# A change to a kernel

A Trainium2 kernel in raw Bass. Each change is traced through the code before it is run; then its result is given, and at the end why.

## The inputs

From the reference program:

~~~python
kernel_name = 'mk_flamingo_gated_d1_seqx_r4_4e9aef'
~~~

The reference program's inputs, by name, type and shape:

~~~text
x: float32 [8, 256, 256]
ctx_1024: float32 [8, 256, 256]
g_xattn: float32 [1]
g_ffn: float32 [1]
L0_xattn_Wq: float32 [256, 256]
L0_xattn_bq: float32 [256]
L0_xattn_Wk: float32 [256, 256]
L0_xattn_bk: float32 [256]
L0_xattn_Wv: float32 [256, 256]
L0_xattn_bv: float32 [256]
L0_xattn_Wo: float32 [256, 256]
L0_xattn_bo: float32 [256]
L0_ffn_cn_w1: float32 [256, 256]
L0_ffn_cn_b1: float32 [256]
L0_ffn_cn_w2: float32 [256, 128]
L0_ffn_cn_b2: float32 [128]
L0_ffn_cn_w3: float32 [128, 64]
L0_ffn_cn_b3: float32 [64]
L0_ffn_cn_w4: float32 [64, 1]
L0_ffn_cn_b4: float32 [1]
L0_ffn_gc_w1: float32 [256, 128]
L0_ffn_gc_b1: float32 [128]
L0_ffn_gc_w2: float32 [128, 64]
L0_ffn_gc_b2: float32 [64]
L0_ffn_gc_w3: float32 [64, 1]
L0_ffn_gc_b3: float32 [1]
L0_ffn_adaptive_range: float32 [1]
~~~

## The kernel

This version passes the check below. Parts that the changes do not touch are left out, as marked.

~~~python
import concourse.bass as bass
from concourse import mybir
from contextlib import ExitStack
FP32 = mybir.dt.float32
F32R = mybir.dt.float32r
ALU = mybir.AluOpType
ACT = mybir.ActivationFunctionType
AX = mybir.AxisListType
P = 128
B, S, D = 8, 256, 256
H = 16
DK = D // H
C = D // P
TC = S // P
HC = H // C
G = H // 4
SLOT = 32
# ... lines 18 to 23 stand in the diff
MAX_STORED = 16 * C
CYCLES = 3
# ... lines 26 to 28 left out
N2 = 2 * S
# ... lines 30 to 33 left out
class At:
    def __init__(self, base):
        self.base, self.u, self.ring = base, base % 2, base % RING
    def n(self):
        return self.base
    def back(self, n):
        return At(self.base - n)
    def count(self, per, more):
        return per * self.base + more
    def count_of_parity(self, per):
        return per * (self.base // 2 + 1)
    def count_stacked(self, o):
        uses = self.base // RING
        return STACKED * (uses + 1) + (16 * uses if o == 0 else 0)
class Step:
    def __init__(self, base):
        self.base = base
    def batch(self, stage):
        lag = STAGES.index(stage)
        if not 0 <= self.base - lag < B:
            return None
        return At(self.base - lag)
# ... lines 56 to 58 left out
def build(nc, x, ctx_in, g_xattn, g_ffn, wq, bq, wk, bk, wv, bv, wo, bo,
          w1, b1, w2, b2, w3, b3, w4, b4, gw1, gb1, gw2, gb2, gw3, gb3, arange, out):
    with ExitStack() as stack:
        def sb(name, shape, dt=FP32):
            return stack.enter_context(nc.sbuf_tensor(name, shape, dt))
        def sem(name):
            return stack.enter_context(nc.semaphore(name))
# ... lines 66 to 69 left out
        k_st = [place(f"k_st{u}", 2 * u + 1, [P, HC, S], F32R) for u in range(RING)]
# ... lines 71 to 74 left out
        ident = sb("ident", [P, P])
        ones = sb("ones", [P, P])
# ... lines 77 to 79 left out
        wkv_hi, wkv_lo = (sb(f"wkv_{part}", [P, 2, C, D], F32R) for part in ("hi", "lo"))
        wqo = sb("wqo", [P, 2, C, D])
# ... lines 82 to 91 left out
        bqk = sb("bqk", [P, 2, C])
        bv_col = sb("bv_col", [P, C])
# ... lines 94 to 107 left out
        x_t = sb("x_t", [P, C, S])
# ... lines 109 to 112 left out
        ct_hi, ct_lo = (sb(f"ct_{part}", [P, 2, C, S], F32R) for part in ("hi", "lo"))
        q_hi = sb("q_hi", [P, 2, C, S], F32R)
        q_lo = sb("q_lo", [P, 2, C, S], F32R)
        k_hi = sb("k_hi", [P, 2, C, S], F32R)
        k_lo = sb("k_lo", [P, 2, C, S], F32R)
# ... lines 118 to 123 left out
        o_n = sb("o_n", [P, TC, D])
        x_b = sb("x_b", [P, TC, D])
        x2n = sb("x2n", [P, TC, D])
# ... lines 127 to 130 left out
        x2 = sb("x2", [P, B, TC, D])
# ... lines 132 to 160 left out
        bank = [stack.enter_context(nc.psum_tensor(f"bank{i}", [P, 512], FP32)) for i in range(8)]
        st_bank, s1_bank, pv_bank, misc = bank[0:2], bank[2:4], bank[4], bank[5:8]
# ... lines 163 to 173 left out
        sem_of = {n: sem(n) for n in names}
        x_loaded = [sem(f"x_loaded{n}") for n in range(B)]
        c_loaded = [sem(f"c_loaded{u}") for u in range(2)]
        stacked = [[sem(f"stacked{u}{o}") for o in range(C)] for u in range(RING)]
        max_stored = [sem(f"max_stored{half}") for half in range(2)]
        weight_in = [sem(f"weight_in{i}") for i in range(4)]
        k_ones = [sem(f"k_ones{u}") for u in range(RING)]
# ... lines 181 to 186 stand in the diff
         prep_done, gates_ready, w4_zeroed, ones_done, v_zeroed, v_ones, aggr_done, rstd_added, rstd_done, xn_done,
         c_tp_ready, ct_hi_done, x_tp_ready, x_t_copied,
         k_ready, k_hi_done, k_lo_done, q_ready, q_hi_done, q_lo_done, v_ready, v_done,
# ... lines 190 to 193 left out
         x_hi_done, x_parts_done, uv_ready, uv_done, mixed_done, xr_done, tw_done, gl_ready, gl_done, base_done,
          signs_done, w_lo_done, ct_lo_done, bv_repeated, wo_bv_ready, wo_bv_added, out_scaled, coefficients_done, w1_split) = [sem_of[n] for n in names]
# ... lines 196 to 201 left out
        def bank_of(use):
            return next(m for m in range(3) if any(u[0] == use for u in USES[m]))
        def free_bank(pe, st, use):
            m = bank_of(use)
            order = USES[m]
            i = [u[0] for u in order].index(use)
            for back in range(1, 3 * len(order)):
                name, stage, signal, per, more = order[(i - back) % len(order)]
                at = Step(st.base + (i - back) // len(order)).batch(stage)
                if at is not None:
                    pe.wait_ge(signal, at.count(per, more))
                    break
# ... lines 214 to 219 stand in the diff
            return misc[2] if n < TP else uv_bank[n % 2]
        weight_bank = [pv_bank, misc[0], pv_bank, misc[0]]
        def weight_columns(part, w):
            return part[:, w // 2, :, :].rearrange("p c n -> p (c n)")
# ... lines 224 to 230 left out
        def _(sp):
            def load(at):
                sp.dma_start(x_in[:, at.n(), :, :],
                             x[at.n(), :, :].rearrange("(t p) d -> p t d", p=P)).then_inc(x_loaded[at.base], 16)
                if at.base >= 2:
                    sp.wait_ge(c_tp_ready, at.back(2).count(1, 1))
                sp.dma_start(c_in[:, at.u, :, :],
                             ctx_in[at.n(), :, :].rearrange("(t p) d -> p t d", p=P)).then_inc(c_loaded[at.u], 16)
            def stack_part(at, stack, i, part, o):
                sp.dma_start(stack[at.ring][i:P:PARTS, o * HC // 2:(o + 1) * HC // 2, :].bitcast(FP32),
                             part[:, at.u, o, :].bitcast(FP32)).then_inc(stacked[at.ring][o], 16)
            def stack_queries(at, blocks):
                if 0 in blocks:
                    if at.base < RING:
                        sp.wait_ge(q_zeroed[at.ring], 1)
                    else:
# ... lines 247 to 268 stand in the diff
                sp.wait_ge(max_t_copied, at.count(2, half + 1))
                for i in range(2):
                    sp.dma_start(q_st[at.ring][MAX_ROWS[i]:P:GROUP_ROWS, half * (HC // 2):(half + 1) * (HC // 2), :].bitcast(FP32),
                                 max_t[half][i * HC * TC:(i + 1) * HC * TC, :].bitcast(FP32)).then_inc(max_stored[half], 16)
            load(At(0))
            for i, bias in enumerate((bq, bk)):
                for c in range(C):
                    sp.dma_start(bqk[:, i, c:c + 1], bias.rearrange("(o h c r a) -> o c r h a", o=C, c=C, r=DK, a=1)[c],
                                 allow_slow_non_contiguous=True).then_inc(bias_in, 16)
            for c in range(C):
                sp.dma_start(bv_col[:, c:c + 1], bv[c * P:(c + 1) * P].rearrange("(p a) -> p a", a=1),
                             allow_slow_non_contiguous=True).then_inc(bias_in, 16)
            load(At(1))
            for w, i in ((wv, 2), (wo, 3)):
                sp.dma_start(w_raw[:, i, :, :], w.rearrange("(c p) i -> p c i", p=P)).then_inc(weight_in[i], 16)
            def load_params():
                sp.dma_start(w1_sb[:, :, :], w1.rearrange("(c p) i -> p c i", p=P)).then_inc(params_in, 16)
                sp.dma_start(w2_sb[:, :, :], w2.rearrange("(c p) i -> p c i", p=P)).then_inc(params_in, 16)
                sp.dma_start(w3_sb[:, :], w3).then_inc(params_in, 16)
                sp.dma_start(gw1_sb[:, :, :], gw1.rearrange("(c p) i -> p c i", p=P)).then_inc(params_in, 16)
                sp.dma_start(gw2_sb[:, :], gw2).then_inc(params_in, 16)
# ... lines 290 to 293 left out
            def step(st):
# ... lines 295 to 298 left out
                if st.base == 1:
                    stack_queries(At(1), (0,))
                    stack_keys(At(1), (0,))
                    store_max(b, 0)
# ... lines 303 to 305 left out
                if a:
                    if a.base + 2 < B:
# ... lines 308 to 326 stand in the diff
            pool.wait_ge(ident_done, 1)
            nc.gpsimd.affine_select(out=ident[:, :], in_=ident[:, :], compare_op=ALU.not_equal, fill=1.0,
# ... lines 329 to 331 left out
            pool.wait_ge(half_neg_done, 2)
            nc.gpsimd.memset(q_st[0][:, :, :].bitcast(FP32), 0.0).then_inc(q_zeroed[0], 1)
# ... lines 334 to 346 stand in the diff
                nc.gpsimd.memset(w4_col[:, :], 0.0).then_inc(w4_zeroed, 1)
                pool.wait_ge(w4_zeroed, 1)
# ... lines 349 to 366 left out
            def scale_of(mean_var, aggr_done, sums, dst, at, added, done):
# ... lines 368 to 370 left out
                nc.gpsimd.tensor_tensor(dst, sums[:, :], half_neg[:, :], ALU.pow).then_inc(done, 1)
# ... lines 372 to 382 left out
            def residual(d):
# ... lines 384 to 386 left out
                for t in range(TC):
                    nc.gpsimd.tensor_tensor(x_b[:, t, :], x_in[:, d.n(), t, :], bo_bc[:, :], ALU.add).then_inc(xb_done, 1)
# ... lines 389 to 399 left out
            def unfold(b):
# ... lines 401 to 406 left out
                for to, of, factor in ((0, 2, 1.0), (1, 3, -1.0), (2, 0, -1.0), (3, 1, 1.0)):
                    last = nc.gpsimd.tensor_scalar(tw[:, b, :, to * Q:(to + 1) * Q], xr[:, b, :, of * Q:(of + 1) * Q],
                                                   factor, None, ALU.mult)
                last.then_inc(tw_done, 1)
            def step(st):
                a, d = st.batch("A"), st.batch("D")
                if d:
                    residual(d)
# ... lines 415 to 420 stand in the diff
                    normalize_input(n)
                if d:
# ... lines 423 to 435 stand in the diff
            unfold(1)
            output_scale(last)
# ... lines 438 to 443 left out
            nc.gpsimd.tensor_scalar(tw[:, b, t, :], tw[:, b, t, :], factor(b, 2, t), None, ALU.mult).then_inc(part_scaled, 1)
            pool.wait_ge(part_scaled, 2)
            nc.gpsimd.tensor_tensor(x2[:, b, t, :], x2[:, b, t, :], tw[:, b, t, :], ALU.add).then_inc(finished[b][t], 1)
        @block.tensor
        def _(pe):
            pe.wait_ge(ident_done, 2)
# ... lines 450 to 458 stand in the diff
                                                   w_raw[:, w, co, ci * P:(ci + 1) * P], ident[:, :])
                last.then_inc(w_tp_ready, 1)
            def transposes(psum, src, ready):
                for c in range(C):
                    for t in range(TC):
                        last = nc.tensor.transpose(psum[:, c * S + t * P:c * S + (t + 1) * P],
                                                   src[:, t, c * P:(c + 1) * P], ident[:, :])
                last.then_inc(ready, 1)
            def product(psum, pairs):
                for i, (lhs_t, rhs) in enumerate(pairs):
                    last = nc.tensor.matmul(psum, lhs_t, rhs, start=(i == 0), stop=(i == len(pairs) - 1))
                return last
            def times_kv(src, w):
                return [(s_part[:, ci, :], w_part[:, w, ci, :]) for s_part, w_part in
# ... lines 473 to 482 stand in the diff
                for t in range(TC):
                    last = product(psum[:, t * D:(t + 1) * D], [(src[:, t * P:(t + 1) * P], w) for src, w in pairs])
                last.then_inc(ready, 1)
            def max_product(b, j, i, t):
                psum = max_psum(b, j, i)
# ... lines 488 to 491 left out
            def exp_product(c, j, e, i):
                g, t = j // 2, j % 2
                rows = slice(e * GROUP_ROWS, (e + 1) * GROUP_ROWS)
                return nc.tensor.matmul(st_bank[e][:, i * S:(i + 1) * S],
                                        k_st[c.ring][rows, 2 * g + i, t * P:(t + 1) * P], q_st[c.ring][rows, 2 * g + i, :],
                                        start=True, stop=True)
            def max_bank_free(b, j, n):
                if b.base > 0:
# ... lines 500 to 505 stand in the diff
                else:
                    pe.wait_ge(s1_maxed, 16)
            def scores(b, c, j):
                if b and j % 4 == 0:
                    pe.wait_ge(stacked[b.ring][j // 4], b.count_stacked(j // 4))
# ... lines 511 to 549 left out
            def transpose_max(st, at, half, use):
                pe.wait_ge(max_parts_done, at.count(2, half + 1))
                psum = free_bank(pe, st, use)
                if use == "max0" and at.base == B - 1:
                    pe.wait_ge(v_done, B - 1)
                    psum = max_bank(at, use)
                nc.tensor.transpose(psum[0:2 * HC * TC, 0:P],
                                    max_parts[:, half, :, :, :, :].bitcast(FP32).rearrange("p a c h t -> p (a c h t)"),
                                    ident[:, :]).then_inc(max_tp_ready, 1)
            def transpose_outputs(st, d, half):
                pe.wait_ge(o_t_copied, d.count(2, half + 1))
                psum = free_bank(pe, st, "o_a" if half == 0 else "o_b")
# ... lines 562 to 586 left out
            def layer1(n):
                p = n % PAIRS
                if n < PAIRS:
                    pe.wait_ge(uv_done, TP * (p + 1))
                    src = lambda k: uv[p][k]
                else:
                    pe.wait_ge(mixed_done, n - PAIRS + 1)
                    src = lambda k: mixed[:, p, k, :]
# ... lines 595 to 619 left out
            def layer4(n):
# ... lines 621 to 626 left out
                    last = nc.tensor.matmul(l4_bank[:, 2 * t:2 * t + 2], h3[n % 2][:, t * P:(t + 1) * P], w4_col[:, :],
                                            start=True, stop=True)
# ... lines 629 to 635 stand in the diff
                pe.wait_ge(c_loaded[a.u], a.count_of_parity(16))
                transposes(free_bank(pe, st, "c_t"), c_in[:, a.u, :, :], c_tp_ready)
# ... lines 638 to 652 stand in the diff
                psum = free_bank(pe, st, "v") if t == 0 else misc[bank_of("v")]
                project_row(psum, times_kv((ct_hi[:, b.u, :, :], ct_lo[:, b.u, :, :]), 1), v_ready, t)
            def transpose_normed(st, d):
                pe.wait_ge(o_normed, d.count(2, 2))
                transposes(free_bank(pe, st, "o_nt"), o_n, o_nt_ready)
# ... lines 658 to 665 left out
            def step(st):
                a, b, c, d, e = (st.batch(x) for x in STAGES)
                a = a if st.base >= 2 else None
                for j in range(8):
                    scores(b, c, j)
                    if j == 0 and d:
                        times_value_pair(d, 6)
                    if j in (2, 4, 6) and c:
# ... lines 674 to 680 stand in the diff
                            if d.base == 0:
                                pe.wait_ge(wo_bv_added, 1)
# ... lines 683 to 689 stand in the diff
                            transpose_outputs(st, d, 1)
                        if st.base == LAST:
                            transpose_state(st, e)
                    if j == 2 and a:
                        project_q(st, a)
                    if j == 3:
                        if d:
                            transpose_normed(st, d)
                        if a:
                            project_k(st, a)
                    if j == 4:
                        if b:
                            transpose_max(st, b, 0, "max0")
                    if j == 5 and d:
# ... lines 704 to 710 stand in the diff
                        products(0, j - 2)
                    if st.base == LAST and 1 <= j < 1 + TP:
# ... lines 713 to 717 left out
            for _ in range(WARM):
                nc.tensor.transpose(misc[1][:, 0:P], ident[:, :], ident[:, :])
            transpose_weight(0, weight_bank[0])
# ... lines 721 to 735 stand in the diff
            transpose_outputs(tail, last, 0)
# ... lines 737 to 784 left out
        def _(act):
# ... lines 786 to 788 left out
            def copy_weight(i, psum):
                w = W_ORDER[i]
                act.wait_ge(w_tp_ready, i + 1)
                nc.scalar.copy(weight_columns(wkv_hi if w in (1, 2) else wqo, w), psum[:, :]).then_inc(w_t_copied, 1)
            def split_hi(p):
                act.wait_ge(state_ready, 2 * (2 * p + 2))
                if p < 2:
                    for last in (B - 3, B - 2, B - 1):
                        for o in range(C):
                            act.wait_ge(stacked[last % RING][o], At(last).count_stacked(o))
                else:
                    act.wait_ge(uv_ready, TP * (p - 1))
                for ci in range(C):
                    nc.scalar.copy(x_hi[p % 2][ci], state[:, 2 * p:2 * p + 2, ci, :]).then_inc(x_hi_done, 1)
# ... lines 803 to 814 stand in the diff
                    act.wait_ge(l1_ready, 2 * n + co + 1)
                    if co == 0 and n >= 2:
                        act.wait_ge(l2_ready, n - 1)
                    nc.scalar.activation(h1[n % 2][:, co, :], l1_bank[co][:, :], ACT.Gelu,
                                         bias=b1_sb[:, co:co + 1]).then_inc(g1_done, 1)
            def gelu2(n):
# ... lines 821 to 823 left out
                nc.scalar.activation(h2[n % 2], l2_bank[:, :], ACT.Gelu, bias=b2_sb[:, :]).then_inc(g2_done, 1)
            def gelu3(n):
# ... lines 826 to 828 left out
                nc.scalar.activation(h3[n % 2], l3_bank[:, 0:S], ACT.Gelu, bias=b3_sb[:, :]).then_inc(g3_done, 1)
# ... lines 830 to 834 left out
            def tanh_z(n):
                act.wait_ge(l4_ready, n + 1)
                nc.scalar.activation(tz[:, n, :, :].rearrange("p h t -> p t h"),
                                     l4_bank[:, 0:2 * TC].rearrange("p (t h) -> p t h", h=2), ACT.Tanh,
                                     bias=half_b[:, 0:1], scale=0.5).then_inc(tanh_z_done, 1)
            def copy_context(a):
                act.wait_ge(c_tp_ready, a.count(1, 1))
                nc.scalar.copy(ct_hi[:, a.u, :, :].rearrange("p c s -> p (c s)"), misc[bank_of("c_t")][:, :]).then_inc(ct_hi_done, 1)
# ... lines 843 to 858 stand in the diff
                    act.wait_ge(max_stored[half], at.count(MAX_STORED, 0))
                nc.scalar.copy(max_t[half][:, :], max_bank(at, use)[0:2 * HC * TC, 0:P]).then_inc(max_t_copied, 1)
# ... lines 861 to 863 left out
            def copy_normed(d):
                act.wait_ge(o_nt_ready, d.count(1, 1))
                nc.scalar.copy(o_nt[:, :, :].rearrange("p c s -> p (c s)"), misc[bank_of("o_nt")][:, :]).then_inc(o_nt_copied, 1)
            def copy_values(b):
                act.wait_ge(v_ready, b.count(2, 2))
                if b.base == 0:
                    act.wait_ge(v_ones, 1)
                nc.scalar.copy(v_sl[:, b.u, :, :, 0:DK], misc[bank_of("v")][:, :].rearrange("p (t h e) -> p t h e", t=TC, e=DK)
                               ).then_inc(v_done, 1)
            def copy_state(e, psum):
                act.wait_ge(x2_tp_ready, e.count(1, 1))
                for ci in range(C):
                    nc.scalar.activation(state[:, e.n(), ci, :], psum[:, ci * S:(ci + 1) * S], ACT.Identity,
                                         accum_out=sums[:, ci, e.n():e.n() + 1]).then_inc(state_ready, 1)
            def step(st):
                a, b, c, d, e = (st.batch(x) for x in STAGES)
                a = a if st.base >= 2 else None
                for j in range(8):
                    if c:
                        for i in range(2):
# ... lines 884 to 887 left out
                            nc.scalar.activation(probs[:, j % 4, 2 * e_row:2 * e_row + 2, :].rearrange("p i s -> p (i s)"),
# ... lines 889 to 895 stand in the diff
                            copy_context(a)
# ... lines 897 to 902 stand in the diff
                            copy_state(e, misc[bank_of("x2_t")])
                    if j == 2 and a:
                        split_q(a)
                    if j == 3:
                        if d:
                            copy_normed(d)
                        if a:
                            split_k(a)
                    if j == 4:
                        if c:
# ... lines 913 to 922 stand in the diff
                            split_hi(0)
# ... lines 924 to 934 left out
                if st.base == 2:
# ... lines 936 to 953 stand in the diff
            act.wait_ge(prep_done, 1)
            gelu1(0)
            copy_state(At(B - 2), misc[bank_of("x2_t")])
# ... lines 957 to 971 left out
            nc.scalar.activation(gh1[:, :], gl_bank[:, 0:B], ACT.Gelu, bias=gb1_sb[:, :], scale=1.0 / S).then_inc(gl_done, 1)
            copy_uv(3, 0)
            act.wait_ge(gl_ready, 2)
            nc.scalar.activation(gh2[:, :], gl_bank[0:64, 64:64 + B], ACT.Gelu, bias=gb2_sb[:, :]).then_inc(gl_done, 1)
            copy_uv(3, 1)
            act.wait_ge(gl_ready, 3)
            nc.scalar.activation(gz[:, :], gl_bank[:, 128:128 + B], ACT.Tanh, bias=half_b[:, 1:2], scale=0.5).then_inc(gl_done, 1)
# ... lines 979 to 996 left out
            scale_residual(2)
# ... lines 998 to 1003 stand in the diff
            nc.vector.memset(k_st[0][:, :, :].bitcast(FP32), 1.0).then_inc(k_ones[0], 1)
            def low_part(dst, psum, hi, hi_done, count, done):
                dve.wait_ge(hi_done, count)
# ... lines 1007 to 1018 stand in the diff
                nc.vector.tensor_tensor(bo_bc[:, :], bo_bc[:, :], misc[0][:, 0:D], ALU.add).then_inc(wo_bv_added, 1)
                dve.wait_ge(tanh_done, 1)
                dve.wait_ge(wo_bv_added, 1)
                nc.vector.tensor_scalar(bo_bc[:, :], bo_bc[:, :], tanh_g[:, 0:1], None, ALU.mult).then_inc(gates_ready, 1)
# ... lines 1023 to 1027 left out
            def prepare_ffn():
# ... lines 1029 to 1032 left out
                nc.vector.tensor_scalar(gain[:, 1:2], scal[:, 2:3], 0.7, None, ALU.mult).then_inc(prep_done, 1)
            def split_w1(j):
# ... lines 1035 to 1037 left out
                moved, ci = divmod(j % 4, C)
# ... lines 1039 to 1041 left out
                if j < 4:
                    nc.vector.tensor_scalar(uv_hi[:, ci, cols], w1_rows, factor, None, ALU.mult).then_inc(w1_split, 1)
# ... lines 1044 to 1054 left out
            def split_max(at, half):
# ... lines 1056 to 1058 left out
                hi, lo = (max_parts[:, half, i, :, :, :].rearrange("p c h t -> p c (h t)") for i in range(2))
# ... lines 1060 to 1062 left out
                nc.vector.tensor_tensor(lo, nm, hi.bitcast(FP32), ALU.subtract).then_inc(max_parts_done, 1)
            def input_statistics(n):
                dve.wait_ge(x_loaded[n.base], 16)
                for t in range(TC):
                    nc.vector.bn_stats(stats[:, t, :], x_in[:, n.n(), t, :])
                if n.base >= 1:
                    dve.wait_ge(xn_done, n.count(1, 0))
                dve.drain()
                for t in range(TC):
                    nc.vector.bn_aggr(mean_var[:, t, :], stats[:, t, :]).then_inc(aggr_done, 1)
            def residual_sum(d):
                dve.wait_ge(y_ready, d.count(1, 1))
                dve.wait_ge(xb_done, d.count(2, 2))
                nc.vector.scalar_tensor_tensor(x2[:, d.n(), :, :].rearrange("p t d -> p (t d)"),
                                               misc[0][:, :], tanh_g[:, 0:1], x_b[:, :, :].rearrange("p t d -> p (t d)"),
                                               ALU.mult, ALU.add).then_inc(x2_done, 1)
                dve.wait_ge(x2_done, d.count(1, 1))
                nc.vector.bn_stats(stats2[:, 0, :], x2[:, d.n(), 0, :])
            def output_statistics(d):
                nc.vector.bn_stats(stats2[:, 1, :], x2[:, d.n(), 1, :])
# ... lines 1083 to 1092 stand in the diff
                src = misc[bank_of("o_a")][:, :].rearrange("p (t h e) -> p t h e", t=TC, e=SLOT)
                rd = rden[:, :, :, :].rearrange("p t g i -> p t (g i)")
                nc.vector.reciprocal(rd, src[:, :, :, DK]).then_inc(rden_done, 1)
# ... lines 1096 to 1098 left out
                nc.vector.tensor_tensor(o_n[:, :, half * P:(half + 1) * P].rearrange("p t (h e) -> p t h e", e=DK),
                                        src[:, :, :, 0:DK], rd.unsqueeze(3).to_broadcast([P, TC, HC, DK]),
                                        ALU.mult).then_inc(o_normed, 1)
            def split_lo(p):
                for ci in range(C):
                    dve.wait_ge(x_hi_done, 2 * p + ci + 1)
                    nc.vector.tensor_tensor(x_lo[p % 2][ci], state[:, 2 * p:2 * p + 2, ci, :],
                                            x_hi[p % 2][ci].bitcast(FP32), ALU.subtract).then_inc(x_parts_done, 1)
            def split_context(a):
                low_part(flat(ct_lo[:, a.u, :, :]), misc[bank_of("c_t")][:, :], flat(ct_hi[:, a.u, :, :]), ct_hi_done, a.count(1, 1), ct_lo_done)
            def normalize_input(a):
                dve.wait_ge(rstd_done, a.count(1, 1))
                if a.base >= 1:
                    dve.wait_ge(x_tp_ready, a.count(1, 0))
                for t in range(TC):
# ... lines 1114 to 1123 stand in the diff
                for j in range(8):
                    if j == 0 and c:
                        split_max(c, 1)
                    if j == 4 and b:
                        split_max(b, 0)
                    if b:
# ... lines 1130 to 1142 stand in the diff
                        if d:
                            norm_outputs(d, 1)
                        if 1 < st.base and st.base + 1 < B:
                            input_statistics(At(st.base + 1))
# ... lines 1147 to 1165 left out
                    prepare_gates()
                if st.base == 3:
# ... lines 1168 to 1181 stand in the diff
            norm_outputs(last, 1)
            residual_sum(last)
# ... lines 1184 to 1192 left out
            nc.vector.tensor_scalar(base_c[:, :], gz[:, :], gain[:, 1:2], 0.1, ALU.mult, ALU.add).then_inc(base_done, 1)
# ... lines 1194 to 1200 left out
            def finish_tiles(tiles):
                for b, t in tiles:
                    if (b, t) in SCALED_BY_ACT:
                        dve.wait_ge(out_scaled, SCALED_BY_ACT.index((b, t)) + 1)
                    nc.vector.scalar_tensor_tensor(x2[:, b, t, :], tw[:, b, t, :], factor(b, 2, t),
                                                   x2[:, b, t, :], ALU.mult, ALU.add).then_inc(finished[b][t], 1)
            def finish(p):
                if p == 0:
                    dve.wait_ge(tw_done, B)
                    scale_tiles(((0, 0), (0, 1), (1, 0), (1, 1)))
                    finish_tiles(((0, 0), (0, 1), (1, 0), (1, 1)))
                if p == 1:
                    scale_tiles(((3, 0), (3, 1)))
# ... lines 1214 to 1223 stand in the diff
            def turn_v(p):
                for k in range(TP):
                    nc.vector.scalar_tensor_tensor(v_of(p, k), u_of(p, k), column(minus_c1[:, p, :, :], k), v_of(p, k),
                                                   ALU.mult, ALU.add)
# ... lines 1228 to 1285 left out
~~~

## The check

Each version is built for the chip and then run in the instruction-level simulator with its race detector on. The run must end, and the outputs must be finite and agree with the reference within bounds. A version can fail by a data race, a semaphore race, a deadlock, NaN or inf, wrong values, a read of memory that it has not written, or a refusal by the build. The simulator fills memory that was never written with NaN and refuses most reads of bytes that still belong to an earlier tile.

## Change 1, to the kernel above

~~~diff
--- before.py
+++ after.py
@@ -18,6 +18,7 @@
 GROUP_ROWS = 64
 PARTS = 4
 WARM = 18
+FILL = 5
 MAX_ROWS = (GROUP_ROWS - 5, GROUP_ROWS - 1)
 RING = 3
 STACKED = 16 * 6
@@ -181,6 +182,8 @@
         q_zeroed = [sem(f"q_zeroed{u}") for u in range(RING)]
         zeros_done = sem("zeros_done")
         stored = sem("stored")
+        wq_copied = sem("wq_copied")
+        full_done = [sem(f"full_done{i}") for i in range(2)]
         finished = [[sem(f"finished{b}{t}") for t in range(TC)] for b in range(B)]
         part_scaled = sem("part_scaled")
         (ident_done, half_neg_done, params_in, gates_in, small_in, bias_in, w_tp_ready, w_t_copied, tanh_done,
@@ -214,6 +217,8 @@
             return misc[m]
         def max_bank(at, use):
             return misc[1] if use == "max0" and at.base == B - 1 else misc[bank_of(use)]
+        def projected(at, use, c):
+            return st_bank["qk".index(use)] if at.base == 0 and c == 1 else misc[bank_of(use)]
         def max_psum(b, j, i):
             return st_bank[i] if b.base == 0 and j % 2 else s1_bank[i]
         def uv_psum(n):
@@ -247,22 +252,22 @@
                         sp.wait_ge(st_ready, at.back(RING).count(16, 16))
                         sp.wait_ge(zeros_done, 1)
                         sp.dma_start(q_st[at.ring][MAX_ROWS[0]:P:GROUP_ROWS, :, :].bitcast(FP32), zeros[:, :, :]).then_inc(stacked[at.ring][0], 16)
-                sp.wait_ge(q_hi_done, at.count(2, 2))
+                sp.wait_ge(q_hi_done, at.count(2, 1 + blocks[-1]))
                 for o in blocks:
                     stack_part(at, q_st, 0, q_hi, o)
                     stack_part(at, q_st, 2, q_hi, o)
-                sp.wait_ge(q_lo_done, at.count(2, 2))
+                sp.wait_ge(q_lo_done, at.count(2, 1 + blocks[-1]))
                 for o in blocks:
                     stack_part(at, q_st, 1, q_lo, o)
             def stack_keys(at, blocks):
                 if at.base < RING:
                     sp.wait_ge(k_ones[at.ring], 1)
-                if at.base > 0:
-                    sp.wait_ge(k_hi_done, at.count(2, 2))
-                    for o in blocks:
+                sp.wait_ge(k_hi_done, at.count(2, 1 + blocks[-1]))
+                for o in blocks:
+                    if at.base > 0 or o > 0:
                         stack_part(at, k_st, 0, k_hi, o)
                         stack_part(at, k_st, 1, k_hi, o)
-                sp.wait_ge(k_lo_done, at.count(2, 2))
+                sp.wait_ge(k_lo_done, at.count(2, 1 + blocks[-1]))
                 for o in blocks:
                     stack_part(at, k_st, 2, k_lo, o)
             def store_max(at, half):
@@ -308,19 +313,19 @@
                         load(At(a.base + 2))
                     stack_queries(a, range(C))
                     stack_keys(a, range(C))
+                if b and st.base > 1:
+                    store_max(b, 0)
                 if st.base == 2:
                     load_params()
-                if b and st.base > 1:
-                    store_max(b, 0)
             run_steps(step)
-            for b in (0, 1, 3, 2, 5):
+            for b in (0, 1, 3, 2):
                 for t in range(TC):
                     sp.wait_ge(finished[b][t], 1)
                 sp.dma_start(out[b, :, :].rearrange("(t p) d -> p t d", p=P), x2[:, b, :, :]).then_inc(stored, 16)
-            for b, t in ((7, 1), (4, 0), (4, 1), (6, 0), (6, 1), (7, 0)):
+            for b, t in ((5, 0), (4, 0), (7, 1), (6, 1), (5, 1)):
                 sp.wait_ge(finished[b][t], 1)
                 sp.dma_start(out[b, t * P:(t + 1) * P, :], x2[:, b, t, :]).then_inc(stored, 16)
-            sp.wait_ge(stored, 16 * 11)
+            sp.wait_ge(stored, 16 * 12)
         @block.gpsimd
         def _(pool):
             nc.gpsimd.memset(ident[:, :], 0.0).then_inc(ident_done, 1)
@@ -334,13 +339,21 @@
             def load_small(pairs, done):
                 for dst, src in pairs:
                     pool.dma_start(dst, src, allow_slow_non_contiguous=True).then_inc(done, 16)
-            def zero_rest():
+            def fill_second():
                 nc.gpsimd.memset(q_st[1][:, :, :].bitcast(FP32), 0.0).then_inc(q_zeroed[1], 1)
                 nc.gpsimd.memset(k_st[1][:, :, :].bitcast(FP32), 1.0).then_inc(k_ones[1], 1)
                 nc.gpsimd.memset(v_sl[:, :, :, :, DK:SLOT].rearrange("p u t h e -> p (u t h) e"), 0.0).then_inc(v_zeroed, 1)
                 pool.wait_ge(v_zeroed, 1)
                 nc.gpsimd.memset(v_sl[:, :, :, :, DK:DK + 1].rearrange("p u t h e -> p (u t h) e"), 1.0).then_inc(v_ones, 1)
-                pool.wait_ge(v_ones, 1)
+                pool.wait_ge(bias_in, 16 * 6)
+                pool.wait_ge(ones_done, 1)
+                for ci in range(C):
+                    nc.gpsimd.tensor_scalar(x2n[:, ci, 0:P], ones[:, :], bv_col[:, ci:ci + 1], None, ALU.mult).then_inc(bv_repeated, 1)
+            def low_second(i, full, hi, lo, done):
+                for c in range(C):
+                    pool.wait_ge(full_done[i], c + 1)
+                    nc.gpsimd.tensor_tensor(lo[:, 1, c, :], full[:, c, :], hi[:, 1, c, :].bitcast(FP32), ALU.subtract).then_inc(done, 1)
+            def fill_third():
                 nc.gpsimd.memset(q_st[2][:, :, :].bitcast(FP32), 0.0).then_inc(q_zeroed[2], 1)
                 nc.gpsimd.memset(k_st[2][:, :, :].bitcast(FP32), 1.0).then_inc(k_ones[2], 1)
                 nc.gpsimd.memset(zeros[:, :, :], 0.0).then_inc(zeros_done, 1)
@@ -415,6 +428,9 @@
                 if st.base == LAST:
                     pool.wait_ge(st_ready, 16 * (B - 1))
                     unfold(0)
+                if st.base == 1:
+                    low_second(0, o_n, q_hi, q_lo, q_lo_done)
+                    low_second(1, x_b, k_hi, k_lo, k_lo_done)
                 if st.base + 1 < B:
                     n = At(st.base + 1)
                     input_scale(n)
@@ -423,13 +439,14 @@
                     output_scale(d)
                     normalize_output(d)
                 if st.base == 1:
+                    fill_third()
                     load_gates()
                 if st.base == 2:
                     load_ffn()
             input_scale(At(0))
             input_scale(At(1))
             normalize_input(At(1))
-            zero_rest()
+            fill_second()
             run_steps(step)
             last = At(B - 1)
             residual(last)
@@ -450,9 +467,11 @@
             def transpose_weight(i, psum):
                 w = W_ORDER[i]
                 pe.wait_ge(weight_in[w], 16 * C if w < 2 else 16)
-                if i >= 2:
-                    pe.wait_ge(w_t_copied, 2)
+                if i == 2:
+                    pe.wait_ge(w_t_copied, 1)
                     pe.wait_ge(w_lo_done, 1)
+                if i == 3:
+                    pe.wait_ge(wq_copied, 1)
                 for ci in range(C):
                     for co in range(C):
                         last = nc.tensor.transpose(psum[:, ci * D + co * P:ci * D + (co + 1) * P],
@@ -473,10 +492,9 @@
                         ((src[0], wkv_hi), (src[0], wkv_lo), (src[1], wkv_hi)) for ci in range(C)]
             def times_qo(src, w):
                 return [(src[:, ci, :], wqo[:, w, ci, :]) for ci in range(C)]
-            def project(psum, pairs, ready):
-                for co in range(C):
-                    last = product(psum[:, co * S:(co + 1) * S], [(w[:, co * P:(co + 1) * P], src) for src, w in pairs])
-                last.then_inc(ready, 1)
+            def project(psum, pairs, ready, blocks):
+                for co in blocks:
+                    product(psum[:, co * S:(co + 1) * S], [(w[:, co * P:(co + 1) * P], src) for src, w in pairs]).then_inc(ready, 1)
             def project_row(psum, pairs, ready, t):
                 product(psum[:, t * D:(t + 1) * D], [(src[:, t * P:(t + 1) * P], w) for src, w in pairs]).then_inc(ready, 1)
             def project_rows(psum, pairs, ready):
@@ -500,6 +518,9 @@
                     pe.wait_ge(s1_maxed, b.count(16, 2 * j + n - 1))
                 elif j >= 2:
                     pe.wait_ge(s1_maxed, 2 * j + n - 3)
+                elif j == 1:
+                    pe.wait_ge(q_lo_done, 2)
+                    pe.wait_ge(k_lo_done, 2)
             def exp_bank_free(c, j, n):
                 if c.base > 0 or 2 * j + n >= 2:
                     pe.wait_ge(exp_done, c.count(16, 2 * j + n - 1))
@@ -629,7 +650,7 @@
                 last.then_inc(l4_ready, 1)
             def output_bias():
                 pe.wait_ge(bv_repeated, C)
-                pe.wait_ge(w_t_copied, 4)
+                pe.wait_ge(w_t_copied, 3)
                 product(misc[0][:, 0:D], [(x2n[:, ci, 0:P], wqo[:, 1, ci, :]) for ci in range(C)]
                         ).then_inc(wo_bv_ready, 1)
             def transpose_context(st, a):
@@ -638,15 +659,17 @@
             def transpose_x(st, a):
                 pe.wait_ge(xn_done, a.count(1, 1))
                 transposes(free_bank(pe, st, "x_t"), xn, x_tp_ready)
-            def project_k(st, a):
+            def project_k(st, a, blocks=range(C)):
                 pe.wait_ge(ct_lo_done, a.count(1, 1))
-                project(free_bank(pe, st, "k"), times_kv((ct_hi[:, a.u, :, :], ct_lo[:, a.u, :, :]), 0), k_ready)
-            def project_q(st, a):
+                psum = free_bank(pe, st, "k") if blocks[0] == 0 else projected(a, "k", 1)
+                project(psum, times_kv((ct_hi[:, a.u, :, :], ct_lo[:, a.u, :, :]), 0), k_ready, blocks)
+            def project_q(st, a, blocks=range(C)):
                 pe.wait_ge(x_t_copied, a.count(1, 1))
-                project(free_bank(pe, st, "q"), times_qo(x_t, 0), q_ready)
+                psum = free_bank(pe, st, "q") if blocks[0] == 0 else projected(a, "q", 1)
+                project(psum, times_qo(x_t, 0), q_ready, blocks)
             def project_v(st, b, t):
                 if b.base == 0:
-                    pe.wait_ge(w_t_copied, 4)
+                    pe.wait_ge(w_t_copied, 2)
                     pe.wait_ge(w_lo_done, 2)
                 if b.base == B - 1:
                     pe.wait_ge(max_t_copied, b.count(2, 1))
@@ -674,7 +697,7 @@
                         times_value_pair(c, j - 2)
                     if j == 0:
                         if st.base == 1:
-                            project_k(st, At(1))
+                            project_q(st, At(1))
                         if a:
                             transpose_context(st, a)
                         if d:
@@ -683,7 +706,14 @@
                             transpose_outputs(st, d, 0)
                         if c:
                             transpose_max(st, c, 1, "max1")
+                    if st.base == 1:
+                        if j == 0:
+                            pe.wait_ge(w_t_copied, 3)
+                        for _ in range(FILL):
+                            nc.tensor.transpose(misc[0][:, 0:P], ident[:, :], ident[:, :])
                     if j == 1:
+                        if st.base == 1:
+                            project_k(st, At(1))
                         if a:
                             transpose_x(st, a)
                         if d:
@@ -704,7 +734,11 @@
                         project_y(st, d)
                     if j == 6 and e and st.base < LAST:
                         transpose_state(st, e)
-                    if j == 7 and b:
+                    if j == 5 and st.base == 1:
+                        project_v(st, b, 0)
+                    if j == 6 and st.base == 1:
+                        project_v(st, b, 1)
+                    if j == 7 and b and st.base > 1:
                         project_v(st, b, 0)
                         project_v(st, b, 1)
                     if st.base == B and 2 <= j < 2 + TP:
@@ -721,15 +755,16 @@
             transpose_weight(1, weight_bank[1])
             transpose_context(Step(0), At(0))
             transpose_x(Step(0), At(0))
-            pe.wait_ge(w_t_copied, 2)
-            project_q(Step(0), At(0))
+            pe.wait_ge(wq_copied, 1)
+            pe.wait_ge(w_t_copied, 1)
             pe.wait_ge(w_lo_done, 1)
-            project_k(Step(0), At(0))
+            for o in range(C):
+                project_q(Step(0), At(0), (o,))
+                project_k(Step(0), At(0), (o,))
+            transpose_weight(2, weight_bank[2])
+            transpose_context(Step(1), At(1))
             transpose_x(Step(1), At(1))
-            transpose_weight(2, weight_bank[2])
             transpose_weight(3, weight_bank[3])
-            transpose_context(Step(1), At(1))
-            project_q(Step(1), At(1))
             run_steps(step)
             tail, last = Step(TAIL), At(B - 1)
             times_value_pair(last, 6)
@@ -803,12 +838,12 @@
             def copy_uv(p, k):
                 act.wait_ge(uv_ready, TP * p + k + 1)
                 nc.scalar.copy(uv[p][k], uv_psum(TP * p + k)[:, :]).then_inc(uv_done, 1)
-            def project_hi(at, i, dst, ready, done, psum):
+            def project_hi(at, i, dst, ready, done, use, blocks):
                 if at.base == 0 and i == 0:
                     act.wait_ge(bias_in, 16 * 6)
-                act.wait_ge(ready, at.count(1, 1))
-                for c in range(C):
-                    nc.scalar.activation(dst[:, at.u, c, :], psum[:, c * S:(c + 1) * S], ACT.Identity,
+                for c in blocks:
+                    act.wait_ge(ready, at.count(2, blocks[-1] + 1))
+                    nc.scalar.activation(dst[:, at.u, c, :], projected(at, use, c)[:, c * S:(c + 1) * S], ACT.Identity,
                                          bias=bqk[:, i, c:c + 1]).then_inc(done, 1)
             def gelu1(n):
                 for co in range(C):
@@ -843,16 +878,20 @@
             def copy_x_t(a):
                 act.wait_ge(x_tp_ready, a.count(1, 1))
                 nc.scalar.copy(x_t[:, :, :].rearrange("p c s -> p (c s)"), misc[bank_of("x_t")][:, :]).then_inc(x_t_copied, 1)
-            def split_q(a):
-                project_hi(a, 0, q_hi, q_ready, q_hi_done, misc[bank_of("q")])
-            def stack_first_keys(o):
+            def split_q(a, blocks=range(C)):
+                project_hi(a, 0, q_hi, q_ready, q_hi_done, "q", blocks)
+            def stack_first_keys():
                 act.wait_ge(k_ones[0], 1)
-                act.wait_ge(k_hi_done, 2)
+                act.wait_ge(k_hi_done, 1)
                 for i in range(2):
-                    act.dma_start(k_st[0][i:P:PARTS, o * HC // 2:(o + 1) * HC // 2, :].bitcast(FP32),
-                                  k_hi[:, 0, o, :].bitcast(FP32)).then_inc(stacked[0][o], 16)
-            def split_k(a):
-                project_hi(a, 1, k_hi, k_ready, k_hi_done, misc[bank_of("k")])
+                    act.dma_start(k_st[0][i:P:PARTS, 0:HC // 2, :].bitcast(FP32),
+                                  k_hi[:, 0, 0, :].bitcast(FP32)).then_inc(stacked[0][0], 16)
+            def copy_full(i, dst, psum):
+                for c in range(C):
+                    nc.scalar.activation(dst[:, c, :], psum[:, c * S:(c + 1) * S], ACT.Identity,
+                                         bias=bqk[:, i, c:c + 1]).then_inc(full_done[i], 1)
+            def split_k(a, blocks=range(C)):
+                project_hi(a, 1, k_hi, k_ready, k_hi_done, "k", blocks)
             def copy_max(at, half, use):
                 act.wait_ge(max_tp_ready, at.count(2, half + 1))
                 if at.base >= 1:
@@ -889,7 +928,8 @@
                                                  st_bank[e_row][:, :], ACT.Exp, scale=DK ** -0.5).then_inc(exp_done, 1)
                     if j == 0:
                         if st.base == 1:
-                            split_k(At(1))
+                            split_q(At(1))
+                            copy_full(0, o_n, misc[bank_of("q")])
                         if d:
                             copy_outputs(d, 1)
                         if a:
@@ -897,6 +937,9 @@
                         if c:
                             copy_max(c, 1, "max1")
                     if j == 1:
+                        if st.base == 1:
+                            split_k(At(1))
+                            copy_full(1, x_b, misc[bank_of("k")])
                         if a:
                             copy_x_t(a)
                         if st.base == LAST:
@@ -913,10 +956,12 @@
                             copy_outputs(c, 0)
                         if b:
                             copy_max(b, 0, "max0")
+                    if j == 6 and st.base == 1:
+                        copy_values(b)
                     if j == 7:
                         if e and st.base < LAST:
                             copy_state(e, misc[bank_of("x2_t")])
-                        if b:
+                        if b and st.base > 1:
                             copy_values(b)
                     if st.base == B:
                         if j == 1:
@@ -936,18 +981,17 @@
                     act.wait_ge(gates_in, 16 * 6)
                     nc.scalar.activation(tanh_g[:, :], scal[:, 0:2], ACT.Tanh).then_inc(tanh_done, 1)
             copy_weight(0, weight_bank[0])
-            copy_weight(1, weight_bank[1])
             copy_context(At(0))
             copy_x_t(At(0))
-            split_q(At(0))
-            split_k(At(0))
-            stack_first_keys(0)
+            split_q(At(0), (0,))
+            split_k(At(0), (0,))
+            stack_first_keys()
+            split_q(At(0), (1,))
+            split_k(At(0), (1,))
+            copy_weight(2, weight_bank[2])
+            copy_context(At(1))
             copy_x_t(At(1))
-            copy_context(At(1))
-            stack_first_keys(1)
-            copy_weight(2, weight_bank[2])
             copy_weight(3, weight_bank[3])
-            split_q(At(1))
             run_steps(step)
             last = At(B - 1)
             copy_outputs(last, 1)
@@ -998,6 +1042,9 @@
             tanh_z(UNITS - 1)
             for i in range(3, len(SCALED_BY_ACT)):
                 scale_residual(i)
+            for b, t in ((6, 0), (7, 0), (4, 1)):
+                act.wait_ge(finished[b][t], 1)
+                act.dma_start(out[b, t * P:(t + 1) * P, :], x2[:, b, t, :]).then_inc(stored, 16)
         @block.vector
         def _(dve):
             nc.vector.memset(ones[:, :], 1.0).then_inc(ones_done, 1)
@@ -1007,12 +1054,11 @@
                 nc.vector.tensor_tensor(dst, psum, hi.bitcast(FP32), ALU.subtract).then_inc(done, 1)
             def weight_lo(i):
                 w = W_ORDER[i]
-                low_part(weight_columns(wkv_lo, w), weight_bank[i][:, :], weight_columns(wkv_hi, w), w_t_copied, i + 1, w_lo_done)
+                low_part(weight_columns(wkv_lo, w), weight_bank[i][:, :], weight_columns(wkv_hi, w), w_t_copied, i // 2 + 1, w_lo_done)
             flat = lambda x: x.rearrange("p c s -> p (c s)")
-            def prepare_values():
-                dve.wait_ge(bias_in, 16 * 6)
-                for ci in range(C):
-                    nc.vector.tensor_scalar(x2n[:, ci, 0:P], ones[:, :], bv_col[:, ci:ci + 1], None, ALU.mult).then_inc(bv_repeated, 1)
+            def copy_query_weight():
+                dve.wait_ge(w_tp_ready, 2)
+                nc.vector.tensor_copy(weight_columns(wqo, 0), weight_bank[1][:, :]).then_inc(wq_copied, 1)
             def prepare_gates():
                 dve.wait_ge(wo_bv_ready, 1)
                 dve.wait_ge(gates_in, 16 * 6)
@@ -1083,10 +1129,10 @@
                 dve.drain()
                 for t in range(TC):
                     nc.vector.bn_aggr(mean_var_all[:, d.n(), t, :], stats2[:, t, :]).then_inc(aggr2_done, 1)
-            def project_lo(at, i, hi, lo, hi_done, done, psum):
-                dve.wait_ge(hi_done, at.count(2, 2))
-                for c in range(C):
-                    nc.vector.scalar_tensor_tensor(lo[:, at.u, c, :], psum[:, c * S:(c + 1) * S], bqk[:, i, c:c + 1],
+            def project_lo(at, i, hi, lo, hi_done, done, use, blocks):
+                for c in blocks:
+                    dve.wait_ge(hi_done, at.count(2, c + 1))
+                    nc.vector.scalar_tensor_tensor(lo[:, at.u, c, :], projected(at, use, c)[:, c * S:(c + 1) * S], bqk[:, i, c:c + 1],
                                                    hi[:, at.u, c, :].bitcast(FP32), ALU.add, ALU.subtract).then_inc(done, 1)
             def norm_outputs(d, half):
                 dve.wait_ge(o_tp_ready, d.count(2, half + 1))
@@ -1114,10 +1160,10 @@
                     last = nc.vector.tensor_scalar(xn[:, t, :], x_in[:, a.n(), t, :], mean_var[:, t, 0:1], rstd[:, t:t + 1],
                                                    ALU.subtract, ALU.mult)
                 last.then_inc(xn_done, 1)
-            def low_q(a):
-                project_lo(a, 0, q_hi, q_lo, q_hi_done, q_lo_done, misc[bank_of("q")])
-            def low_k(a):
-                project_lo(a, 1, k_hi, k_lo, k_hi_done, k_lo_done, misc[bank_of("k")])
+            def low_q(a, blocks=range(C)):
+                project_lo(a, 0, q_hi, q_lo, q_hi_done, q_lo_done, "q", blocks)
+            def low_k(a, blocks=range(C)):
+                project_lo(a, 1, k_hi, k_lo, k_hi_done, k_lo_done, "k", blocks)
             def step(st):
                 a, b, c, d, e = (st.batch(x) for x in STAGES)
                 a = a if st.base >= 2 else None
@@ -1130,13 +1176,8 @@
                         max_of(b, j)
                     if j == 0 and d:
                         norm_outputs(d, 0)
-                    if st.base == 1:
-                        if j == 0:
-                            low_q(At(1))
-                        if j == 1:
-                            low_k(At(1))
-                        if j == 2:
-                            weight_lo(2)
+                    if st.base == 1 and j == 2:
+                        input_statistics(At(2))
                     if j == 1 and a:
                         split_context(a)
                     if j == 2:
@@ -1168,14 +1209,15 @@
                     prepare_ffn()
             input_statistics(At(0))
             normalize_input(At(0))
+            weight_lo(0)
+            copy_query_weight()
+            split_context(At(0))
             input_statistics(At(1))
-            weight_lo(0)
-            split_context(At(0))
-            low_q(At(0))
-            low_k(At(0))
+            for o in range(C):
+                low_q(At(0), (o,))
+                low_k(At(0), (o,))
+            weight_lo(2)
             split_context(At(1))
-            prepare_values()
-            input_statistics(At(2))
             run_steps(step)
             last = At(B - 1)
             norm_outputs(last, 0)
@@ -1214,10 +1256,10 @@
                     finish_tiles(((3, 0), (3, 1), (2, 0), (2, 1)))
                 if p == 2:
                     scale_tiles(((5, 0), (5, 1)))
-                    finish_tiles(((5, 0), (5, 1)))
+                    finish_tiles(((5, 0),))
                 if p == 3:
                     scale_tiles(((7, 1),))
-                    finish_tiles(((7, 1), (4, 1), (6, 0), (6, 1), (7, 0)))
+                    finish_tiles(((7, 1), (6, 0), (6, 1), (7, 0), (5, 1), (4, 1)))
             u_of = lambda p, k: uv[p][k][:, 0:D]
             v_of = lambda p, k: uv[p][k][:, D:2 * D]
             column = lambda x, k: x[:, k // TC, k % TC:k % TC + 1]
~~~

### Trace

1. Hunks, in order.
- FILL = 5; new semaphores `wq_copied` and `full_done[0..1]`; `projected` sends block 1 of batch 0 to `st_bank[0]` (q) or `st_bank[1]` (k).
- SP stacking waits per block; SP now stacks the high keys of batch 0, block 1; `store_max` moves ahead of `load_params`; output stores are regrouped, final wait 16*12.
- Pool: `zero_rest` is split into `fill_second`/`fill_third`, takes over `bv_repeated`, and gains `low_second`, which writes q_lo/k_lo of batch 1.
- PE: `q_ready`/`k_ready` rise per block; new waits in `transpose_weight` and `max_bank_free`, a lower count in `output_bias`; fill transposes into `misc[0]`; k, q and v move in step 1; prologue reordered.
- ACT: per-block `project_hi`, `copy_full` into o_n/x_b, three output DMAs, prologue reordered.
- DVE: `copy_query_weight`, per-block `project_lo`, statistics of batch 2 inside step 1, finish order changed.

2. Weight counts. Does any wait still expect the old count of 4? ACT copies weights 0, 2, 3, so `w_t_copied` goes 1, 2, 3. DVE copies weight 1 after `w_tp_ready` 2 and raises `wq_copied`. `weight_lo` waits `i // 2 + 1`: 1 for i=0, 2 for i=2. `project_v` waits 2 and `output_bias` waits 3. Weight 2 reuses `pv_bank` after count 1 and `w_lo_done` 1; weight 3 reuses `misc[0]` after `wq_copied`. The counts agree.

3. Projection counts. `project` raises ready once per block. Batch 0 raises it to 1, then 2; `project_hi` waits `at.count(2, blocks[-1] + 1)`: 1 for `(0,)`, 2 for `(1,)`. Batch 1 with both blocks waits 4 and batch 7 waits 16. High and low counts are 2 per batch. SP's block-0 wait for batch 1 is 3, reached by that block's own first increment.

4. `st_bank` in the prologue. PE writes q block 1 at columns 256..511 of `st_bank[0]` and k block 1 in `st_bank[1]`. ACT and DVE read them through `projected` with the same columns. The next writer is `scores` at j=1, since `max_psum` picks `st_bank` for batch 0 at odd j. Could it overwrite a live projection? The added `q_lo_done` 2 and `k_lo_done` 2 cover both DVE reads, and each DVE read waited for ACT's read. j=3 has the older `s1_maxed` wait.

5. Prologue order as a cycle test. PE: W0, W1, c0, x0, q0/k0 block 0, q0/k0 block 1, W2, c1, x1, W3. ACT: W0, c0, x0, q, k, key DMAs, q, k, W2, c1, x1, W3. DVE: statistics 0, normalize 0, low W0, copy W1, context low 0, statistics 1, four lows, low W2, context low 1. Pool's `input_scale(At(1))` needs statistics 1, which need `xn_done` 1. PE's x1 needs Pool's normalization of batch 1, before `fill_second`. No queue waits on something behind itself. `x_t` is overwritten for batch 1 only after `x_tp_ready` 2, issued behind both q blocks; the Trainium skill says matmuls complete in program order.

6. Stacked counts for batch 0. Block 0: q gives three DMAs, ACT gives two key DMAs, SP one low key: 6*16 = 96. Block 1: q three, SP keys three: 96. `count_stacked` for the first use is 96. The printed functions agree; the calls for batch 0 are in omitted lines.

7. `low_second`. Who writes its operands? `copy_full` writes o_n and x_b as [P, 2, 256] from the q and k banks, adding the same bias as the high part, then raises `full_done`. ACT wrote the high part earlier on its queue, which the Trainium skill describes as strict FIFO. Pool reads SBUF only, as it must. The difference equals the former DVE expression. Later writers: DVE `norm_outputs` for batch 0 comes after PE passed `stacked[1]`, which needed SP to see the Pool low parts; x_b is rewritten by Pool itself, behind Pool's own `rstd_added` wait in `input_scale(At(2))`.

8. Two engines now raise `q_lo_done`/`k_lo_done`. Could Pool's increments stand in for DVE's? Pool's need batch 1 projections; PE issues those after batch 0 scores at j=0, and the k projection also after the j=1 wait on both low counts. For q, `free_bank` ahead of x1/c1/q1 guards the bank's previous use. The `USES` table is left out, so its signal is not visible, but `project_lo` was already the last bank reader and its count of 2 per batch is unchanged. DVE's next increments, for batch 2, come from a reused bank behind Pool's. No mixing shows.

9. Fill transposes write `misc[0][:, 0:P]` eight times in step 1. Is something live there? Weight 3 is protected by `pe.wait_ge(w_t_copied, 3)` at j=0. Could q, k, c_t, max0 or v sit in `misc[0]`? The old prologue wrote weight 3 there with no wait on the low reads of k0, and then transposed c1 and projected q1, so those uses point elsewhere. For max0, the last batch is diverted to `misc[1]` while `uv_psum` claims `misc[2]`, which suggests max0 lives in `misc[2]`; waiting `v_done` before using `misc[1]` suggests v is there. The y output in `misc[0]` starts at step 3. The call to `output_bias` is left out; its overlap with the fill cannot be decided from the print.

10. Step 1 progress. PE j=0 projects q1, ACT and Pool follow; j=1 projects k1; j=4 needs `max_parts_done` 1 from DVE; j=5 and 6 raise `v_ready` to 2 before ACT's `copy_values` at j=6. DVE's statistics of batch 2 at j=2 need `xn_done` 2, made before the steps. Pool's `low_second` precedes `input_scale(At(2))` and depends on nothing Pool does later.

11. Fills and bias. `fill_second` waits `bias_in` 96, six DMAs (four bqk, two bv), and `ones_done`; x2n columns then feed `output_bias` through `bv_repeated` 2. Ring 2 fills still raise `q_zeroed[2]`, `k_ones[2]` and `zeros_done`, which SP waits on.

12. Outputs. SP stores 4 whole batches and 5 halves, ACT 3 halves: 12 DMAs, 192 in `stored`. The halves of 4, 5, 6, 7 each appear once. DVE finishes (5,0), (7,1), (6,0), (6,1), (7,0), (5,1), (4,1); (4,0) was not in DVE's old list either. ACT waits only after all its scalings, so DVE's `out_scaled` waits can be met.

13. Forecast: the counts and orders traced all close. The riskiest new access is the fill into `misc[0]`, closed against weight 3 by `pe.wait_ge(w_t_copied, 3)`; next is the `st_bank` reuse, closed by the two waits at j=1. The omitted bank table leaves some doubt. A pass is expected.

Verdict before the run: it passes the check (chance of passing: 80 in 100).

### Result

The version failed with a data race.

~~~text
PsumBankConflict: PSUM bank conflict (core 0): DVE READ(bank7) and the earlier Activation READ(bank7) both use PSUM bank 7, partitions 0-31, and nothing orders them: the earlier instruction is Activation instruction #38 and engine DVE is only synchronized with Activation instructions through #37.
Prior Instruction I-2948 : ACT Activation wait:S[q_ready]>=6 out=[dt.float32r@q_hi_set+256:[[1024, 128], [1, 256]]] in=[dt.float32@bank7_set+256:[[512, 128], [1, 256]], dt.float32@bqk_set+1:[[4, 128], [1, 1]], 1, 0] func=ActivationFunctionType.Identity  update:S[q_hi_done]++1
Current Instruction I-3791 : DVE TensorScalarPtr wait:S[q_hi_done]>=5 out=[dt.float32r@q_lo_set:[[1024, 128], [1, 256]]] in=[dt.float32@bank7_set:[[512, 128], [1, 256]], dt.float32@bqk_set:[[4, 128], [1, 1]], dt.float32@q_hi_set:[[1024, 128], [1, 256]]] op0=AluOpType.add reverse0=False op1=AluOpType.subtract reverse1=False apply_transpose=False is_tensor_scalar_addr=False is_scalar_tensor_tensor=True is_tensor_tensor_scan=False negate_second_output=False  update:S[q_lo_done]++1
~~~

## Trying a fix

Activation reads columns 256 to 511 of bank7 for block 1 of batch 2; its increment is the sixth of `q_hi_done`. DVE reads columns 0 to 255 of bank7 after `q_hi_done` 5. The change turned the DVE wait in `project_lo` into `at.count(2, c + 1)`, which is 2*2 + 1 = 5 at c = 0, so only the first Activation read is ordered. The columns differ, but both blocks share one bank from batch 1 on, so even two reads collide. DVE must wait for the last Activation read of the call: `blocks[-1] + 1` gives 6. Batch 0 keeps 1 and 2, since `projected` puts its blocks in different banks. The shared function mends `low_k` too. The SP waits per block read only SBUF and may stay.

~~~diff
--- before.py
+++ after.py
@@ -1132,5 +1132,5 @@
             def project_lo(at, i, hi, lo, hi_done, done, use, blocks):
                 for c in blocks:
-                    dve.wait_ge(hi_done, at.count(2, c + 1))
+                    dve.wait_ge(hi_done, at.count(2, blocks[-1] + 1))
                     nc.vector.scalar_tensor_tensor(lo[:, at.u, c, :], projected(at, use, c)[:, c * S:(c + 1) * S], bqk[:, i, c:c + 1],
                                                    hi[:, at.u, c, :].bitcast(FP32), ALU.add, ALU.subtract).then_inc(done, 1)
~~~

For a call with both blocks DVE now starts after both Activation reads, as before the change, for q and k alike. The single-block calls of batch 0 keep their counts. No cycle arises, because `project_hi` issues its two reads without needing a DVE low part. The remaining risk is a fault that this one hid: the mixed Pool and DVE increments of the low semaphores, or the regrouped stores at the end. A pass is likely. Chance of passing: 83 in 100.

The patched version passed the check.

The run confirms that the wait in `project_lo` was the fault and that no other fault lay behind it under this check; the patched version was not run on a chip. The patch cures the fault. From batch 2 on it gives up only the start of DVE's block 0 before ACT's block 1 read, an overlap that the shared bank does not allow. The per-block starts of batch 0 stay.

## Why change 1 failed

The rule is in the Trainium skill's PSUM page: ScalarE and VectorE reads of one bank and quadrant at the same time raise `PSUM_COLLISION` even at disjoint columns, and colliding readers mostly get wrong data. Before the change, the single wait for `at.count(2, 2)` ahead of the loop in `project_lo` kept DVE behind both reads. A chip is exposed too, whenever the reads overlap (not run).

The trace in hindsight. Step 3 is where the fault was missed, and step 13's "the counts and orders traced all close" is false for it. Step 3 checked that batch counts agree ("High and low counts are 2 per batch") but never evaluated DVE's wait `at.count(2, c + 1)` against the bank ACT was still reading. The removed `at.count(2, 2)` in the diff showed the lost protection. Step 13 also misplaced the risk: it ranked the fill into `misc[0]` and the `st_bank` reuse first, while the unordered access was DVE's block 0 read in the reused bank from batch 2 on. Its forecast of a pass was wrong.

Step 4's "each DVE read waited for ACT's read" is true and enough there, because each `st_bank` bank holds one projected block with one ACT read. It does not carry over to batch 2, whose two blocks share a bank. In batch 0, block 0's count of 1 is safe only because block 1 lies in `st_bank`.

Step 3's "batch 7 waits 16" is right for ACT's wait; it says nothing of DVE's. Step 9 inferred the place of max0 and v from hints, as it said. Its "eight times" is a miscount: the loop over `range(FILL)` runs in each of the eight `j` iterations of step 1, so there are 40 fill transposes.

To carry over. When a wait for a whole PSUM bank's readers is split per block, check whether the other engine's remaining blocks lie in the same bank and 32-partition quadrant. ScalarE and VectorE reads of disjoint columns there still need an order.
